# A change to a kernel

A Trainium2 kernel in Tile. Each change is traced through the code before it is run; then its result is given, and at the end why.

## The reference

~~~python
import numpy as np
import jax
import jax.numpy as jnp
def _softmax(x, axis=-1):
    return jax.nn.softmax(x, axis=axis)
def _gelu(x):
    return jax.nn.gelu(x, approximate=True)
def _silu(x):
    return jax.nn.silu(x)
def _sigmoid(x):
    return jax.nn.sigmoid(x)
def _layernorm(x, axis=-1, eps=1e-05):
    m = jnp.mean(x, axis=axis, keepdims=True)
    v = jnp.var(x, axis=axis, keepdims=True)
    return (x - m) / jnp.sqrt(v + eps)
def _scatter_add(tgt, idx, src, axis=0):
    return tgt.at[idx].add(src)
def _segment_sum(src, seg, n):
    return jax.ops.segment_sum(src, seg, n)
kernel_name = 'mk_gnn_ffn_d1_gnn_r8_071fa7'
def setup_inputs(seed: int=0):
    np.random.seed(seed)
    _w = jnp.asarray
    def _rec_inputs():
        import jax
        import jax.numpy as jnp
        _gk = jax.random.key(seed)
        x = -0.0003713 + 1 * jax.random.normal(jax.random.fold_in(_gk, 1), (6250, 256), jnp.float32)
        src = jax.random.randint(jax.random.fold_in(_gk, 2), (100000,), 0, 6250, jnp.int32)
        dst = jnp.minimum((6250 * jax.random.uniform(jax.random.fold_in(_gk, 3), (100000,)) ** 2.0).astype(jnp.int32), 49999)
        _o = jnp.argsort(dst, stable=True)
        src = src[_o]
        dst = dst[_o]
        edge_attr_96 = -4.21973e-05 + 0.999841 * jax.random.normal(jax.random.fold_in(_gk, 12), (100000, 96), jnp.float32)
        return (x, src, dst, edge_attr_96)
    x, src, dst, edge_attr_96 = _rec_inputs()
    def _L0_gnn_setup():
        import jax, jax.numpy as jnp
        import numpy as np
        N_NODES = 6250
        N_EDGES = 100000
        EDGE_F = 96
        NODE_F = 256
        GLOB_F = 64
        HIDDEN = 1024
        N_GRAPHS = 8
        MLP_IN = NODE_F + 3 * EDGE_F + GLOB_F
        key = jax.random.key(seed)
        ks = jax.random.split(key, 9)
        x = jax.random.normal(ks[0], (N_NODES, NODE_F), dtype=jnp.float32)
        edge_attr = jax.random.normal(ks[1], (N_EDGES, EDGE_F), dtype=jnp.float32)
        u = jax.random.normal(ks[2], (N_GRAPHS, GLOB_F), dtype=jnp.float32)
        W1 = jax.random.normal(ks[3], (MLP_IN, HIDDEN), dtype=jnp.float32) * (1.0 / np.sqrt(MLP_IN))
        b1 = jax.random.normal(ks[4], (HIDDEN,), dtype=jnp.float32) * 0.01
        W2 = jax.random.normal(ks[5], (HIDDEN, NODE_F), dtype=jnp.float32) * (1.0 / np.sqrt(HIDDEN))
        b2 = jax.random.normal(ks[6], (NODE_F,), dtype=jnp.float32) * 0.01
        edge_index = jax.random.randint(ks[7], (2, N_EDGES), 0, N_NODES, dtype=jnp.int64 if jax.config.jax_enable_x64 else jnp.int32)
        batch = jnp.sort(jax.random.randint(ks[8], (N_NODES,), 0, N_GRAPHS, dtype=jnp.int32))
        return {'x': x, 'edge_attr': edge_attr, 'u': u, 'W1': W1, 'b1': b1, 'W2': W2, 'b2': b2, 'edge_index': edge_index, 'batch': batch}
    _L0_gnn_all = _L0_gnn_setup()
    _L0_gnn_in = {k: v for k, v in _L0_gnn_all.items() if k in ('u', 'W1', 'b1', 'W2', 'b2')}
    del _L0_gnn_all
    def _L0_ffn_setup():
        import jax, jax.numpy as jnp
        import numpy as np
        B, S, H, F, E, K = (8, 512, 256, 512, 16, 2)
        EPS = 1e-05
        key = jax.random.key(seed)
        ks = jax.random.split(key, 9)
        sc = 0.02
        return {'x': jax.random.normal(ks[0], (B, S, H), dtype=jnp.float32), 'gate_w': jax.random.normal(ks[1], (H, E), dtype=jnp.float32) * sc, 'gate_b': jnp.zeros((E,), dtype=jnp.float32), 'w1': jax.random.normal(ks[2], (E, H, F), dtype=jnp.float32) * sc, 'b1': jnp.zeros((E, F), dtype=jnp.float32), 'w2': jax.random.normal(ks[3], (E, F, H), dtype=jnp.float32) * sc, 'b2': jnp.zeros((E, H), dtype=jnp.float32), 'gamma': jnp.ones((H,), dtype=jnp.float32), 'beta': jnp.zeros((H,), dtype=jnp.float32)}
    _L0_ffn_all = _L0_ffn_setup()
    _L0_ffn_in = {k: v for k, v in _L0_ffn_all.items() if k in ('gate_w', 'gate_b', 'w1', 'b1', 'w2', 'b2', 'gamma', 'beta')}
    del _L0_ffn_all
    return {'x': x, 'src': src, 'dst': dst, 'edge_attr_96': edge_attr_96, 'L0_gnn_u': _L0_gnn_in['u'], 'L0_gnn_W1': _L0_gnn_in['W1'], 'L0_gnn_b1': _L0_gnn_in['b1'], 'L0_gnn_W2': _L0_gnn_in['W2'], 'L0_gnn_b2': _L0_gnn_in['b2'], 'L0_ffn_gate_w': _L0_ffn_in['gate_w'], 'L0_ffn_gate_b': _L0_ffn_in['gate_b'], 'L0_ffn_w1': _L0_ffn_in['w1'], 'L0_ffn_b1': _L0_ffn_in['b1'], 'L0_ffn_w2': _L0_ffn_in['w2'], 'L0_ffn_b2': _L0_ffn_in['b2'], 'L0_ffn_gamma': _L0_ffn_in['gamma'], 'L0_ffn_beta': _L0_ffn_in['beta']}
def reference(x, src, dst, edge_attr_96, L0_gnn_u, L0_gnn_W1, L0_gnn_b1, L0_gnn_W2, L0_gnn_b2, L0_ffn_gate_w, L0_ffn_gate_b, L0_ffn_w1, L0_ffn_b1, L0_ffn_w2, L0_ffn_b2, L0_ffn_gamma, L0_ffn_beta):
    import jax
    import jax.numpy as jnp
    def _L0_gnn_ref(x, edge_attr, u, W1, b1, W2, b2, edge_index, batch):
        import jax, jax.numpy as jnp
        import numpy as np
        N_NODES = 6250
        N_EDGES = 100000
        EDGE_F = 96
        NODE_F = 256
        GLOB_F = 64
        HIDDEN = 1024
        N_GRAPHS = 8
        MLP_IN = NODE_F + 3 * EDGE_F + GLOB_F
        col = edge_index[1]
        n = x.shape[0]
        out1 = jax.ops.segment_sum(edge_attr, col, num_segments=n)
        cnt = jax.ops.segment_sum(jnp.ones((edge_attr.shape[0], 1), edge_attr.dtype), col, num_segments=n)
        out2 = jax.ops.segment_max(edge_attr, col, num_segments=n)
        out2 = jnp.where(cnt > 0, out2, jnp.zeros_like(out2))
        out3 = out1 / jnp.maximum(cnt, 1.0)
        h = jnp.concatenate([x, out1, out2, out3, u[batch]], axis=1)
        h = jax.nn.relu(h @ W1 + b1) @ W2 + b2
        return h + x
    def _L0_ffn_ref(x, gate_w, gate_b, w1, b1, w2, b2, gamma, beta):
        import jax, jax.numpy as jnp
        import numpy as np
        B, S, H, F, E, K = (8, 512, 256, 512, 16, 2)
        EPS = 1e-05
        gate_logits = x @ gate_w + gate_b
        topk_vals, topk_idx = jax.lax.top_k(gate_logits, K)
        topk_w = jax.nn.softmax(topk_vals, axis=-1)
        h = jax.nn.relu(jnp.einsum('bsh,ehf->bsef', x, w1) + b1)
        expert_out = jnp.einsum('bsef,efh->bseh', h, w2) + b2
        sel = jnp.take_along_axis(expert_out, topk_idx[:, :, :, None], axis=2)
        moe = jnp.sum(topk_w[..., None] * sel, axis=2)
        y = x + moe
        mu = jnp.mean(y, axis=-1, keepdims=True)
        var = jnp.var(y, axis=-1, keepdims=True)
        return (y - mu) / jnp.sqrt(var + EPS) * gamma + beta
    edge_index = jnp.stack([src, dst])
    batch0 = jnp.zeros((6250,), jnp.int32)
    x = x + _L0_gnn_ref(_layernorm(x, axis=-1), edge_attr_96, L0_gnn_u, L0_gnn_W1, L0_gnn_b1, L0_gnn_W2, L0_gnn_b2, edge_index, batch0)
    x = x + _L0_ffn_ref(_layernorm(x, axis=-1)[None], L0_ffn_gate_w, L0_ffn_gate_b, L0_ffn_w1, L0_ffn_b1, L0_ffn_w2, L0_ffn_b2, L0_ffn_gamma, L0_ffn_beta)[0]
    return x
_drawn_inputs = setup_inputs
def setup_inputs(seed=0):
    import zlib
    import numpy as np
    out = dict(_drawn_inputs(seed))
    spreads = {'L0_ffn_gate_b': (0.0, 0.384),
     'L0_ffn_b1': (0.0, 0.8),
     'L0_ffn_b2': (0.0, 0.367),
     'L0_ffn_gamma': (1.0, 0.2),
     'L0_ffn_beta': (0.0, 0.274)}
    factors = {'L0_gnn_b1': 8.0, 'L0_gnn_b2': 8.0, 'L0_ffn_w1': 3.094}
    for name, (base, spread) in spreads.items():
        noise = np.random.default_rng([zlib.crc32(name.encode()), seed]).standard_normal(out[name].shape)
        drawn = base * np.exp(spread * noise) if base else spread * noise
        out[name] = jnp.asarray(drawn.astype(out[name].dtype))
    for name, factor in factors.items():
        out[name] = (out[name] * factor).astype(out[name].dtype)
    return out
~~~

## The kernel

This version passes the check below. Parts that the changes do not touch are left out, as marked.

~~~python
from contextlib import ExitStack
import concourse.bass as bass
import concourse.tile as tile
from concourse import mybir
from concourse.bass import IndirectOffsetOnAxis, ds
from concourse.masks import make_identity
from concourse._compat import with_exitstack
F32 = mybir.dt.float32
BF16 = mybir.dt.bfloat16
I32 = mybir.dt.int32
U32 = mybir.dt.uint32
AF = mybir.ActivationFunctionType
OP = mybir.AluOpType
# ... lines 14 to 18 left out
RR = 8
GW = 2
WE = 20
JR = (6, 5, 5, 10, 21, 20, 28)
GR = (1, 1, 1, 2, 3, 2, 1)
JS = 3
KB = 250
GS = 4
# ... lines 27 to 30 left out
SLOTS = 12
SLOT = 4.6
IB = (1, 1, 1, 2, 3, 5)
# ... lines 34 to 54 left out
):
    nc = tc.nc
    N, D = x.shape
    E, EF = edge.shape
# ... lines 59 to 61 left out
    NT = N // P
# ... lines 63 to 65 left out
    HC = HID // 128
# ... lines 67 to 71 left out
    NB = (2 * N - NE) // SB + NE
    DR = D + 2
    NG = (NT + GS - 1) // GS
    ER = EP * sum(JR)
    REG = [(ER - EP * sum(JR[:c + 1]), j) for c, j in enumerate(JR)]
    N0 = NT - GS * (NG - 1)
    GRP = [(GS * (NG - 1 - g), GS * (NG - 1 - g) + (GS if g else N0)) for g in range(NG)]
    assert N == NT * P and E == EJ * P and ER % (E // 100) == 0 and NT % FS == 0 and GW + sum(GR) == NG and sum(IB) == NG
    assert NA <= -(-(2 * (N - P * GRP[-2][1]) - NE * (SB - 1)) // SB)
    assert NT <= GS * NE and wpack.shape[1] == WROW and D == DC * 128 and GF <= 128 and EF <= 128
    assert N0 == 2 and GW == 2 and WE <= RR * JS and P * GRP[GW - 1][0] <= EP * JR[0] <= ER // 2 and all(i == 1 for i in IB[:GW])
# ... lines 83 to 85 left out
    x1_d = dram.tile([N, D], F32, name="x1_d")
    xg_d = dram.tile([NE * N, DR], F32, name="xg_d")
    y_d = dram.tile([2 * N, D], F32, name="y_d")
# ... lines 89 to 92 left out
    nc.gpsimd.iota(row_i, pattern=[[1, 128]], base=0, channel_multiplier=0,
                   allow_small_or_imprecise_dtypes=True)
    part_i = const.tile([128, 1], F32, name="part_i")
    nc.gpsimd.iota(part_i, pattern=[[0, 1]], base=0, channel_multiplier=1,
# ... lines 97 to 102 left out
    nc.gpsimd.iota(node_i, pattern=[[P, NT]], base=0, channel_multiplier=1,
                   allow_small_or_imprecise_dtypes=True)
    place_i = const.tile([P, NT, 2], F32, name="place_i")
    nc.gpsimd.iota(place_i, pattern=[[P, NT], [N, 2]], base=0, channel_multiplier=1,
                   allow_small_or_imprecise_dtypes=True)
    erow = const.tile([P, NE], F32, name="erow")
    nc.gpsimd.iota(erow, pattern=[[N, NE]], base=0, channel_multiplier=0, allow_small_or_imprecise_dtypes=True)
    before = const.tile([128, 128], F32, name="before")
# ... lines 111 to 139 left out
    rawp = edges.enter_context(tc.tile_pool(name="raw", bufs=2, side="right"))
    chunks = []
    for c, j in enumerate(JR):
        k = -(-j // JS)
        cut = [j * i // k for i in range(k + 1)]
        chunks += [(c, cut[i], cut[i + 1] - cut[i]) for i in reversed(range(k))]
    raws = {}
    def load_edges(i):
        c, s, n = chunks[i]
        e0, J = REG[c]
        raw = rawp.tile([P, RR, JS, EF], F32, name="raw")
        src = edge[e0:e0 + EP * J].rearrange("(p r j) f -> p r j f", p=P, j=J)
        for o, i_ in halves(raw[:, :, :n], src[:, :, s:s + n]):
            nc.sync.dma_start(o.rearrange("p r j f -> p r (j f)"), i_.rearrange("p r j f -> p r (j f)"))
        raws[i] = raw
    rwp = edges.enter_context(tc.tile_pool(name="rw", bufs=2, side="right"))
    ix = edges.enter_context(tc.tile_pool(name="ix", bufs=1, side="right"))
    chp = edges.enter_context(tc.tile_pool(name="ch", bufs=1, side="right"))
# ... lines 158 to 160 left out
    ld = mlp.enter_context(tc.tile_pool(name="ld", bufs=2))
# ... lines 162 to 166 left out
    xrp = mlp.enter_context(tc.tile_pool(name="xr", bufs=1))
# ... lines 168 to 181 left out
    def load_all_ids():
        L = L100
        nc.vector.memset(ids100[:, L:], N)
# ... lines 185 to 201 left out
    def limits():
        nc.vector.tensor_scalar(low, part_i[:100], float(ER // L100), float(P * GRP[GW - 1][0]), op0=OP.is_equal, op1=OP.mult)
        nc.vector.memset(limit, 2.0 * N)
        at_p = ix.tile([100, 1], F32, name="at_p")
        for c in range(len(JR) - 1):
            lo, q = P * GRP[GW + sum(GR[:c + 1]) - 1][0], REG[c][0] // L100 - 1
            assert REG[c][0] % L100 == 0
            nc.vector.tensor_scalar(at_p, part_i[:100], float(q), float(lo - 2 * N), op0=OP.is_equal, op1=OP.mult)
            nc.vector.tensor_add(limit, limit, at_p)
    def check_order():
# ... lines 212 to 214 left out
        nc.vector.scalar_tensor_tensor(viol[:, 1, :], ids100[:, 0:L], float(P * GRP[GW - 1][0]), viol[:, 1, :],
                                       op0=OP.is_ge, op1=OP.mult)
    def check_fit():
        L = L100
        red = ix.tile([100, 3], F32, name="red")
        nc.vector.tensor_reduce(red[:, 0:1], viol.rearrange("p h k -> p (h k)"), AX.X, OP.max)
        nc.vector.tensor_tensor(red[:, 1:2], ids100[:, L - 1:L], limit, op=OP.is_ge)
        nc.vector.tensor_tensor(red[:, 2:3], ids100[:, 0:1], low, op=OP.is_lt)
        ps_v = eps.tile([P, 3], F32, name="ps")
        nc.tensor.matmul(ps_v, ones[:100, :P], red, start=True, stop=True)
        bad = ix.tile([P, 1], F32, name="bad")
        nc.vector.tensor_reduce(bad, ps_v, AX.X, OP.add)
        nc.vector.tensor_scalar(misfit, bad[0:1, :], 1.0, None, op0=OP.min)
        nc.vector.tensor_scalar(shift, bad[0:1, :], 1.0, float(EP * JR[0]), op0=OP.min, op1=OP.mult)
        nc.vector.tensor_scalar(nf, bad, 0.0, None, op0=OP.is_equal)
    prevs = {}
    stored = [False] * len(JR)
    def rows_of(c):
        n, r0 = EP * JR[c], EP * sum(JR[:c])
        if c:
            return rows_d[r0:r0 + n, :]
        if not away:
            away.append(nc.sync.value_load(shift[0:1, 0:1], min_val=0, max_val=n))
        return rows_d[ds(away[0], n), :]
    away = []
    def steps():
        for i, (c, s, n) in enumerate(chunks):
            e0, J = REG[c]
            if s + n == J:
                mark_runs(c)
                yield 1.5, False, None
            raw, prev = raws.pop(i), prevs.pop(c, None)
            rw = rwp.tile([P, RR, JS, 2 * EF], F32, name="rw")
            bcast = [P, RR, EF]
            for j in reversed(range(n)):
                x_j, su, mx = raw[:, :, j, :], rw[:, :, j, 0:EF], rw[:, :, j, EF:]
                if prev is None:
                    nc.scalar.copy(su, x_j)
                    nc.scalar.copy(mx, x_j)
                    prev = x_j, x_j
                else:
                    nc.vector.tensor_tensor(su, prev[0], keep[c][:, :, s + j, None].to_broadcast(bcast), op=OP.mult)
                    nc.vector.tensor_tensor(mx, prev[1], bar[c][:, :, s + j, None].to_broadcast(bcast), op=OP.min)
                    yield 1.9, False, None
                    nc.vector.tensor_tensor(su, su, x_j, op=OP.add)
                    nc.vector.tensor_tensor(mx, mx, x_j, op=OP.max)
                    prev = su, mx
                    if j:
                        yield 1.9, True, None
            prevs[c] = prev
            to = rows_of(c).rearrange("(p r j) f -> p r j f", p=P, j=J)
            for o, i_ in halves(to[:, :, s:s + n], rw[:, :, :n]):
                nc.sync.dma_start(o.rearrange("p r j f -> p r (j f)"), i_.rearrange("p r j f -> p r (j f)"))
            if i + 2 < len(chunks):
                load_edges(i + 2)
            yield 1.9, True, c if s == 0 else None
    clock = [-1]
    told = [-1]
    deferred = []
    def for_pe(fn):
        deferred.append((clock[0], fn))
    def tell_pe(now=False):
        while deferred and (now or deferred[0][0] < clock[0]):
            deferred.pop(0)[1]()
            told[0] = -1 if now else clock[0]
    def edge_stream():
        parts, of = [], 0
        def next_part():
            for cost in parts.pop(0)():
                yield cost
            stored[of] = not parts
        def ready():
            return not deferred and (clock[0] < 0 or told[0] < clock[0])
        for cost, whole, end in steps():
            yield cost
            if whole and parts and ready():
                yield from next_part()
            if end is not None:
                while parts:
                    tell_pe(True)
                    yield from next_part()
                parts, of = chain_runs(end), end
                yield from next_part()
        while parts:
            while not ready():
                yield None
            yield from next_part()
    chain = [None]
    def chain_runs(c):
        prev = prevs.pop(c)
        ct = chp.tile([P, RR, 2 * EF], F32, name="ct")
        kb, kp, kb2 = (chp.tile([P, RR], F32, name=nm) for nm in ("kbar", "kp", "kbar2"))
        def over_runs():
            nc.vector.tensor_scalar(kb, kall[:, c], 2.0, -1.0, op0=OP.mult, op1=OP.add)
            nc.vector.tensor_scalar(kb, kb, BIG, None, op0=OP.mult)
            nc.vector.tensor_tensor_scan(kp[:, ::-1], kall[:, c, ::-1], kall[:, c, ::-1], 1.0, op0=OP.mult, op1=OP.min)
            nc.vector.tensor_scalar(kb2, kp, 2.0, -1.0, op0=OP.mult, op1=OP.add)
            nc.vector.tensor_scalar(kb2, kb2, BIG, None, op0=OP.mult)
            run = tuple(a[:, RR - 1, :] for a in prev)
            for h in range(2):
                nc.scalar.copy(ct[:, RR - 1, h * EF:(h + 1) * EF], run[h])
            for r in reversed(range(RR - 1)):
                to = ct[:, r, 0:EF], ct[:, r, EF:]
                nc.vector.scalar_tensor_tensor(to[0], run[0], kall[:, c, r:r + 1], prev[0][:, r, :], op0=OP.mult, op1=OP.add)
# ... lines 319 to 386 left out
        nc.vector.tensor_scalar(before, row_i, part_i, None, op0=OP.is_gt)
# ... lines 388 to 390 left out
    def node_cols(b):
        g0 = sum(IB[:b])
        return GRP[g0 + IB[b] - 1][0], GRP[g0][1]
# ... lines 394 to 396 left out
    def take_blocks(a, z):
# ... lines 398 to 401 left out
        for t in reversed(range(a, z)):
            gbs_[t] = ix.tile([P, KB], I32, name="gb", bufs=5)
            nc.gpsimd.indirect_dma_start(out=gbs_[t], out_offset=None, in_=dst_b,
                                         in_offset=IndirectOffsetOnAxis(ap=blk_i[:, t:t + 1], axis=0))
# ... lines 406 to 420 left out
    def counts(b):
        a, z = node_cols(b)
        cols = slice(a, z)
        cnt = ix.tile([P, GS * max(IB)], F32, name="cnt")[:, 0:z - a]
# ... lines 425 to 427 left out
        nc.vector.tensor_scalar(rc_n[:, cols], cnt, 1.0, None, op0=OP.max)
        nc.vector.reciprocal(rc_n[:, cols], rc_n[:, cols])
        if b < GW:
            nc.vector.tensor_scalar(nw[:, a - W0:z - W0], ne_n[:, cols], nf, None, op0=OP.mult)
    W0 = GRP[GW - 1][0]
    nw = ix.tile([P, NT - W0], F32, name="nw")
    win_i = ix.tile([P, NT - W0], I32, name="win_i")
    flat = edge.rearrange("e f -> (e f)")[:, None]
    base = []
    def index_windows(g):
        a, z = GRP[g]
        n = z - a
        def tmp(name):
            return ix.tile([P, GS * max(IB)], F32, name=name)[:, 0:n]
        end, at_f, thr = tmp("end"), tmp("f"), tmp("m")
        nc.vector.tensor_copy(end, ends[g][:, :n])
        ends[g] = end
        nc.vector.tensor_scalar(at_f, end, float(-WE), 0.0, op0=OP.add, op1=OP.max)
        nc.vector.tensor_scalar(win_i[:, a - W0:z - W0], at_f, float(EF), None, op0=OP.mult)
        nc.vector.tensor_sub(thr, rp[:, a:z], at_f)
        G[g]["mk"] = mk = ix.tile([P, GS, 2, WE], F32, name="mk", bufs=2)
        nc.vector.tensor_tensor(mk[:, :n, 0], row_i[:P, None, 0:WE].to_broadcast([P, n, WE]),
                                thr[:, :, None].to_broadcast([P, n, WE]), op=OP.is_ge)
        nc.vector.tensor_scalar(mk[:, :n, 1], mk[:, :n, 0], 2.0, -1.0, op0=OP.mult, op1=OP.add)
        nc.vector.tensor_scalar(mk[:, :n, 1], mk[:, :n, 1], BIG, None, op0=OP.mult)
        G[g]["at"] = ld.tile([P, GS, 2 * EF], F32, name="at")
        G[g]["a3"] = wk.tile([P, GS, EF], F32, name="a3")
    def take_window(g, i, w):
        j = GRP[g][0] - W0 + i
        nc.gpsimd.indirect_dma_start(out=w.rearrange("p k f -> p (k f)"), out_offset=None, in_=flat,
                                     in_offset=IndirectOffsetOnAxis(ap=win_i[:, j:j + 1], axis=0))
        G[g].setdefault("win", []).append(w)
    def cut_window(g, i, k0, k1, to):
        to = cuts[to] if isinstance(to, int) else to
        for k in range(k0, k1):
            nc.scalar.activation(to[:, k, :], G[g]["win"][i][:, k, :], AF.Copy, scale=G[g]["mk"][:, i, 0, k:k + 1])
    def cut_window_2(g, i, k0, k1, to):
        nc.vector.tensor_tensor(to[:, k0:k1, :], G[g]["win"][i][:, k0:k1, :],
                                G[g]["mk"][:, i, 0, k0:k1, None].to_broadcast([P, k1 - k0, EF]), op=OP.mult)
    def over_window(w, out, op):
        n = WE
        while n > 1:
            h = n // 2
            o = out if n == 2 else w[:, 0:h, :]
            if n % 2:
                nc.vector.tensor_tensor(w[:, 0, :], w[:, 0, :], w[:, n - 1, :], op=op)
            nc.vector.tensor_tensor(o, w[:, 0:h, :] if n > 2 else w[:, 0, :], w[:, h:2 * h, :] if n > 2 else w[:, 1, :], op=op)
            n = h
    def sum_window(g, i, cut):
        over_window(cuts[cut], G[g]["at"][:, i, 0:EF], OP.add)
    def sum_window_2(g, i, cut):
        G[g].setdefault("pw", []).append(pOp.tile([P, D], F32, name="pO")[:, 0:EF])
        for k in range(WE):
            nc.tensor.matmul(G[g]["pw"][i], ident[:P, :P], cut[:, k, :], start=(k == 0), stop=(k == WE - 1))
    def max_window(g, i):
        w = G[g]["win"][i]
        nc.vector.tensor_tensor(w, w, G[g]["mk"][:, i, 1, :, None].to_broadcast([P, WE, EF]), op=OP.min)
        over_window(w, G[g]["at"][:, i, EF:], OP.max)
    def mask_window(g, i):
        gi = G[g]["at"][:, i, :]
        j = GRP[g][0] - W0 + i
        parts = [(gi, gi, base[0][:, j, :])]
        if "pw" in G[g]:
            parts = [(gi[:, 0:EF], G[g]["pw"][i], base[0][:, j, 0:EF]), (gi[:, EF:], gi[:, EF:], base[0][:, j, EF:])]
        for o, v, b in parts:
            nc.vector.scalar_tensor_tensor(o, v, nw[:, j:j + 1], b, op0=OP.mult, op1=OP.add)
    def mean_window(g, i):
        t = GRP[g][0] + i
        nc.scalar.activation(G[g]["a3"][:, i, :], G[g]["at"][:, i, 0:EF], AF.Copy, scale=rc_n[:, t:t + 1])
    def index_nodes(b):
        a, z = node_cols(b)
        n = z - a
        cols = slice(a, z)
        c = region[sum(IB[:b + 1]) - 1]
        def tmp(name, dt=F32):
            return ix.tile([P, GS * max(IB)], dt, name=name)[:, 0:n]
        end = tmp("end")
        nc.vector.tensor_copy(end, ends[b][:, :n])
        ends[b] = end
        f, e0, J, q0, m = tmp("f"), tmp("e0"), tmp("J"), tmp("q0"), tmp("m")
        nc.vector.tensor_scalar(f, rp[:, cols], float(E - 1), None, op0=OP.min)
        nc.vector.memset(e0, float(REG[0][0]))
        nc.vector.memset(J, float(JR[0]))
        nc.vector.memset(q0, 0.0)
        for k in range(1, c + 1):
            nc.vector.tensor_scalar(m, f, float(REG[k - 1][0]), None, op0=OP.is_lt)
            for t, d in ((e0, REG[k][0] - REG[k - 1][0]), (J, JR[k] - JR[k - 1]), (q0, EP)):
                nc.vector.scalar_tensor_tensor(t, m, float(d), t, op0=OP.mult, op1=OP.add)
        q, q_i, rj = tmp("q"), tmp("q_i", I32), tmp("rj")
        nc.vector.reciprocal(rj, J)
        nc.vector.tensor_sub(q, f, e0)
        nc.vector.scalar_tensor_tensor(q, q, 0.5, rj, op0=OP.add, op1=OP.mult)
        nc.vector.tensor_scalar(q, q, -0.5, None, op0=OP.add)
        nc.vector.tensor_copy(q_i, q)
        nc.vector.tensor_copy(q, q_i)
        nc.vector.tensor_scalar(q, q, 1.0, None, op0=OP.add)
        nc.vector.tensor_mul(m, q, J)
        nc.vector.tensor_add(m, m, e0)
        nc.vector.scalar_tensor_tensor(cross[:, cols], end, nf, m, op0=OP.mult, op1=OP.is_gt)
        nc.vector.tensor_scalar(gate_m[:, cols], cross[:, cols], 2.0, -1.0, op0=OP.mult, op1=OP.add)
        nc.vector.tensor_scalar(gate_m[:, cols], gate_m[:, cols], BIG, None, op0=OP.mult)
        nc.vector.tensor_scalar(m, q, float(EP), -2.0 * EP, op0=OP.is_equal, op1=OP.mult)
        nc.vector.tensor_add(q, q, m)
        nc.vector.tensor_add(q, q, q0)
        nc.vector.tensor_scalar(next_i[:, cols], q, nf, 0.0, op0=OP.mult, op1=OP.max)
        nc.vector.scalar_tensor_tensor(m, e0, -2.0, f, op0=OP.mult, op1=OP.add)
        nc.vector.scalar_tensor_tensor(m, J, float(-EP), m, op0=OP.mult, op1=OP.add)
        nc.vector.tensor_scalar(m, m, float(ER), None, op0=OP.add)
        nc.vector.tensor_sub(m, m, node_i[:, cols])
        nc.vector.scalar_tensor_tensor(first_i[:, cols], m, nf, node_i[:, cols], op0=OP.mult, op1=OP.add)
    G = [{} for _ in GRP]
    def take_x(g):
# ... lines 540 to 576 left out
    def take_edges(c, g, i):
        t = GRP[g][0] + i
        if i == 0:
            G[g]["at"] = ld.tile([P, GS, 2 * EF], F32, name="at")
            G[g]["a3"] = wk.tile([P, GS, EF], F32, name="a3")
        nc.gpsimd.indirect_dma_start(out=G[g]["at"][:, i, :], out_offset=None,
                                     in_=rows_d[0:EP * sum(JR[:c + 1]), :],
                                     in_offset=IndirectOffsetOnAxis(ap=first_i[:, t:t + 1], axis=0))
    def take_carry(c, g, i):
        t = GRP[g][0] + i
        cg = ga.tile([P, 2 * EF], F32, name="cg")
        nc.gpsimd.indirect_dma_start(out=cg, out_offset=None, in_=carry_d[0:EP * (c + 1), :],
                                     in_offset=IndirectOffsetOnAxis(ap=next_i[:, t:t + 1], axis=0))
        G[g].setdefault("cg", []).append(cg)
    def join_edges(g, i):
        t, gi, cg = GRP[g][0] + i, G[g]["at"][:, i, :], G[g]["cg"][i]
        nc.vector.scalar_tensor_tensor(gi[:, 0:EF], cg[:, 0:EF], cross[:, t:t + 1], gi[:, 0:EF],
                                       op0=OP.mult, op1=OP.add)
        nc.vector.scalar_tensor_tensor(gi[:, EF:], cg[:, EF:], gate_m[:, t:t + 1], gi[:, EF:],
                                       op0=OP.min, op1=OP.max)
    def mask_edges(g, i):
        t, gi = GRP[g][0] + i, G[g]["at"][:, i, :]
        nc.scalar.activation(gi, gi, AF.Copy, scale=ne_n[:, t:t + 1])
        nc.scalar.activation(G[g]["a3"][:, i, :], gi[:, 0:EF], AF.Copy, scale=rc_n[:, t:t + 1])
    def turn(g, k):
# ... lines 602 to 606 left out
        for i in range(n):
            if k < DC:
                src = G[g]["xn"][:, i, k * 128:(k + 1) * 128]
            else:
                src = G[g]["a3"][:, i, :] if k == DC + 2 else G[g]["at"][:, i, (k - DC) * EF:(k - DC + 1) * EF]
# ... lines 612 to 720 left out
    def send(g, i):
        for k in range(2):
            d = nc.gpsimd.indirect_dma_start(out=xg_d[:, :],
                                             out_offset=IndirectOffsetOnAxis(ap=G[g]["pos"][:, i, k:k + 1], axis=0),
                                             in_=G[g]["xr"][:, i, k, :], in_offset=None)
# ... lines 726 to 728 left out
    MB = {"x1": 0}
    def open_experts():
# ... lines 731 to 734 left out
        for nm, bufs in (("tb", 1), ("wp", 3), ("xg", 4), ("bk", 3)):
            MB[nm] = pools.enter_context(tc.tile_pool(name=nm, bufs=bufs, side="right"))
        tb = MB["tb"]
        MB["half"] = half = tb.tile([128, 2], F32, name="half_i")
        nc.gpsimd.iota(half, pattern=[[1, 2]], base=0, channel_multiplier=2, allow_small_or_imprecise_dtypes=True)
# ... lines 740 to 763 left out
    def table_full():
# ... lines 765 to 776 left out
        nc.vector.scalar_tensor_tensor(er[:n, 1:2], er[:n, 0:1], float(N), jc[:n], op0=OP.mult, op1=OP.add)
# ... lines 778 to 784 left out
    def table_rest():
# ... lines 786 to 809 left out
        nc.vector.scalar_tensor_tensor(er[:, 1:2], er[:, 0:1], float(N), jc, op0=OP.mult, op1=OP.add)
# ... lines 811 to 835 left out
    def load_block(b):
        tab, j = (MB["tab_a"], b) if b < NA else (MB["tab"], b - NA)
        e = nc.sync.value_load(tab[0:1, 0, j:j + 1], min_val=0, max_val=NE - 1)
        r = nc.sync.value_load(tab[0:1, 1, j:j + 1], min_val=0, max_val=NE * N - SB)
# ... lines 840 to 842 left out
        nc.sync.dma_start(wt, wpack[ds(e * 128, 128), :])
        BL[b]["eb"] = eb = MB["wp"].tile([128, D], F32, name="eb")
        nc.sync.dma_start(eb, eb2[ds(e, 1), :].to_broadcast([128, D]))
    def turn_block(b):
        xb = BL[b]["xb"]
        pX = pTp.tile([128, DC, 2, 128], F32, name="pT")
        for k in range(DC):
            for h in range(2):
                nc.tensor.transpose(pX[:, k, h, :], xb[:, h, k * 128:(k + 1) * 128], ident)
        BL[b]["xT"] = xT = MB["bk"].tile([128, DC, SB], F32, name="xT")
        nc.vector.tensor_copy(xT, pX.rearrange("p k h r -> p k (h r)"))
        BL[b]["to"] = to_i = MB["xg"].tile([128, 2], I32, name="to_i")
        nc.vector.tensor_tensor(xb[:, :, 0:D], xb[:, :, 0:D], BL[b]["eb"][:, None, :].to_broadcast([128, 2, D]), op=OP.add)
        if b < NA:
            nc.vector.tensor_copy(to_i, xb[:, :, D + 1])
        else:
            far = MB["xg"].tile([128, 2], F32, name="far")
            nc.vector.tensor_scalar(far, MB["half"], MB["seen"][:, b - NA:b - NA + 1], float(2 * N), op0=OP.is_lt, op1=OP.mult)
            nc.vector.tensor_tensor(to_i, xb[:, :, D + 1], far, op=OP.add)
    def run_block(b, end):
        xT, wt, xb = (BL[b][nm] for nm in ("xT", "wt", "xb"))
        hb = MB["bk"].tile([128, FC, SB], F32, name="hb")
        pB = [pHp.tile([128, 2, SB], F32, name="pH") for _ in range(FC // 2)]
        for half in range(2):
            for i in range(FC // 2):
                m = 2 * i + half
                for k in range(DC):
                    nc.tensor.matmul(pB[i][:, half, :], wt[:, k * FF + m * 128:k * FF + (m + 1) * 128], xT[:, k, :],
                                     start=(k == 0), stop=(k == DC - 1))
                bias = wt[:, B1O + m:B1O + m + 1]
                if half:
                    nc.vector.tensor_scalar(hb[:, m, :], pB[i][:, 1, :], bias, 0.0, op0=OP.add, op1=OP.max)
                else:
                    nc.scalar.activation(hb[:, m, :], pB[i][:, 0, :], AF.Relu, bias=bias)
            if half == 0 and b + 1 < end:
                turn_block(b + 1)
        pY = pOp.tile([128, 2, D], F32, name="pO")
        order = [2 * i + half for half in range(2) for i in range(FC // 2)]
        for h in range(2):
            for m in order:
                nc.tensor.matmul(pY[:, h, :], hb[:, m, h * 128:(h + 1) * 128], wt[:, W2O + m * D:W2O + (m + 1) * D],
                                 start=(m == order[0]), stop=(m == order[-1]))
        yb = MB["bk"].tile([128, 2, D], F32, name="yb")
        nc.vector.tensor_tensor(yb, pY, xb[:, :, 0:D], op=OP.add)
        for h in range(2):
            nc.scalar.activation(yb[:, h, :], yb[:, h, :], AF.Copy, scale=xb[:, h, D:D + 1])
            d = nc.gpsimd.indirect_dma_start(out=y_d[:, :],
                                             out_offset=IndirectOffsetOnAxis(ap=BL[b]["to"][:, h:h + 1], axis=0),
                                             in_=yb[:, h, :], in_offset=None, bounds_check=2 * N - 1, oob_is_err=False)
            tc.declare_no_dep(d.ins, group="back", reason="each row has a place of its own")
            tc.add_to_no_dep_group("back", d.ins)
            nc.gpsimd.memset(gap, 0.0)
        if b + 3 < end:
            load_block(b + 3)
    tasks = []
    def at_slot(T, fn, *a, cost=0.0):
        tasks.append((T, len(tasks), fn, a, cost))
    stream = edge_stream()
    cuts = []
    def edges_until(c):
        while not stored[c]:
            tell_pe(True)
            next(stream, None)
    def run_edges(us):
        while us > 0:
            tell_pe(True)
            us -= next(stream) or 0.0
    region = [None] * GW + [c for c, k in enumerate(GR) for _ in range(k)]
    for g, (a, z) in enumerate(GRP):
        B, n = SLOTS * g, z - a
        for m in range(HC):
            at_slot(B + m, hidden, g, m)
        for i in range(n):
            at_slot(B + HC + i, output, g, i)
    for g, (a, z) in enumerate(GRP):
        B, n = SLOTS * g, z - a
        if g:
            if g > 1:
                at_slot(max(0, B - 20), take_x, g)
                at_slot(B - 14, stats_x, g, 0, cost=1.2)
                at_slot(B - 13, stats_x, g, 1, cost=1.2)
            at_slot(B - 11, root_x, g)
            at_slot(B - 10, scale_x, g, cost=0.5)
            at_slot(B - 9, norm_x, g)
            for i in range(n):
                if g >= GW:
                    late = 3 if g == GW else 0
                    at_slot(B - 10 + late + i // 2, take_edges, region[g], g, i)
                    at_slot(B - 9 + late + i // 2, take_carry, region[g], g, i)
                else:
                    for h in range(2):
                        at_slot(2 * i + h, cut_window, g, i, h * WE // 2, (h + 1) * WE // 2, i % 2)
                    at_slot(2 * i + 2, sum_window, g, i, i % 2, cost=2.5)
                    at_slot(2 * i + 2, max_window, g, i, cost=4.7)
                    at_slot(2 * i + 2, mask_window, g, i, cost=0.4)
                    at_slot(2 * i + 4, mean_window, g, i)
            at_slot(B - 7, keep_x, g)
            for k in range(DC):
                at_slot(B - 6 + k, turn, g, k)
            for i in range(n if g >= GW else 0):
                at_slot(B - (4 if g == GW else 6) + i // 2, join_edges, g, i, cost=0.6)
                at_slot(B - (4 if g == GW else 5) + i // 2, mask_edges, g, i)
            for k in range(DC, DC + 3):
                at_slot(B - 3 + k - DC + (1 if g == GW and k < DC + 2 else 0), turn, g, k)
        for i in range(n):
            at_slot(B + HC + 1 + i, residual, g, i, cost=1.1)
        early = GS - n
        at_slot(B + SLOTS + 1 - early, root_b, g)
        at_slot(B + SLOTS + 2 - early, scale_b, g, cost=0.3)
        at_slot(B + SLOTS + 3, norm_b, g)
        for k in range(DC):
            at_slot(B + SLOTS + 4 + k, turn_b, g, k)
        at_slot(B + SLOTS + 6, logits, g)
        at_slot(B + SLOTS + 7, choose, g, cost=2.2)
        at_slot(B + SLOTS + 8, rank, g, cost=1.3)
        at_slot(B + SLOTS + 9, rank_2, g)
        at_slot(B + SLOTS + 10, place, g, cost=1.5)
        for i in range(n):
            at_slot(B + SLOTS + 11 + i // 2, send, g, i)
    T = SLOTS * (NG - 3) + 21
    at_slot(T, open_experts)
    at_slot(T, count_full)
    at_slot(T + 1, table_full)
    at_slot(T + 3, table_full_2)
    for b in range(3):
        at_slot(T + 4 + b, load_block, b)
    T = SLOTS * (NG - 1) + HC + GRP[-1][1] - GRP[-1][0]
    at_slot(T, turn_block, 0)
    for b in range(NA):
        at_slot(T + 1.6 * b, run_block, b, NB)
    at_slot(T + 13, count_all)
    at_slot(T + 14, table_rest)
    at_slot(T + 15, table_rest_2)
    at_slot(T + 16, open_x1)
    assert 1.6 * (NA - 3) > 16
    for b in range(GW, len(IB)):
        a, z = node_cols(b)
        U = max(0, SLOTS * (sum(IB[:b]) - 1) - 10 - (z - a))
        for i, t in enumerate(reversed(range(a, z))):
            at_slot(U + i, find_block, t)
            at_slot(U + i + GS + 3, find_edge, t)
        for t0 in range(z - GS, a - GS, -GS):
            t1 = t0 + GS
            at_slot(U + z - t1 + GS, take_blocks, max(t0, a), t1, cost=0.5)
        T = max(0, SLOTS * sum(IB[:b]) - 12)
        at_slot(T, bounds, b, cost=0.4)
        at_slot(T + 1, index_nodes, b, cost=4.0)
        at_slot(T + 1, counts, b, cost=1.0)
    def fill_rows():
        nc.vector.memset(fill[:, D + 1:], float(2 * N))
        for h in range(SB // 128):
            nc.gpsimd.dma_start(xg_d.rearrange("(e n) d -> n e d", n=N)[h * 128:(h + 1) * 128],
                                fill[:, None, :].to_broadcast([128, NE, DR]))
    at_slot(7, fill_rows)
    def loads_1():
        take_x(0)
        nc.sync.dma_start(w1x, w1[0:D].rearrange("(k p) h -> p k h", p=128))
        nc.sync.dma_start(w1a, w1[D:D + 3 * EF].rearrange("(k p) h -> p k h", p=EF))
        take_x(1)
        load_ids(0)
    def loads_2():
        nc.gpsimd.dma_start(w1u, w1[D + 3 * EF:D + 3 * EF + GF])
        nc.gpsimd.dma_start(u0, u[0:1].rearrange("a g -> g a"))
        nc.gpsimd.dma_start(b1c, b1.rearrange("(k p) -> p k", p=128))
    def loads_3():
        nc.sync.dma_start(b2b, bass.AP(tensor=b2.tensor, offset=b2.offset, ap=[[0, P], [1, D]]))
        nc.sync.dma_start(gws, gate_w.rearrange("(k p) e -> p k e", p=128))
        nc.sync.dma_start(gbs, bass.AP(tensor=gate_b.tensor, offset=gate_b.offset, ap=[[0, P], [1, NE]]))
    def global_part():
        ps_u = eps.tile([128, HC], F32, name="ps")
        for m in range(HC):
            nc.tensor.matmul(ps_u[:, m:m + 1], w1u[:, m * 128:(m + 1) * 128], u0, start=True, stop=True)
        nc.vector.tensor_add(c1, ps_u, b1c)
    def windows_of(t, n):
        t = t.rearrange("p r j f -> p (r j f)")
        return [t[:, h * WE * EF:(h + 1) * WE * EF].rearrange("p (k f) -> p k f", f=EF) for h in range(n)]
    a, z = GRP[0]
    a1, z1 = GRP[1]
    base.append(chp.tile([P, RR, 2 * EF], F32, name="ct").rearrange("p r f -> p (r f)")[:, 0:(NT - W0) * 2 * EF]
                .rearrange("p (t f) -> p t f", f=2 * EF))
    w1u = wk.tile([P, GS, D], F32, name="xn", bufs=1).rearrange("p i d -> p (i d)")[:GF, 0:HID]
    cut_x = windows_of(xrp.tile([P, GS, 2, DR], F32, name="xr"), 1)[0]
    cut_w = w2s[:P].rearrange("p k d -> p (k d)")[:, 0:WE * EF].rearrange("p (k f) -> p k f", f=EF)
    with tc.manual_schedule():
        load_all_ids()
        loads_1()
        nc.gpsimd.memset(base[0], 0.0)
        loads_2()
        more_constants()
        limits()
        nc.scalar.copy(gap, eps_t[0:1])
        nc.vector.memset(fill, 0.0)
        block_starts()
# ... lines 1036 to 1057 left out
    with tc.If(bad_v != 0):
# ... lines 1059 to 1064 left out
        for lo in range(0, N, NC):
# ... lines 1066 to 1068 left out
            with tc.For_i(0, EJ, 1) as i:
                nc.vector.memset(et[:, EF:], 1.0)
                nc.sync.dma_start(et[:, 0:EF], edge[ds(i * P, P), :])
                nc.sync.dma_start(dt_, dst_v[ds(i, 1), :])
                pt = pTp.tile([128, GS * P], F32, name="pT")[:EF + 1, :P]
                nc.tensor.transpose(pt, et, ident[:P, :P])
                nc.vector.tensor_scalar(df, dt_, float(-lo), None, op0=OP.add)
                nc.vector.tensor_scalar(far, df, 0.0, float(2 * N), op0=OP.is_lt, op1=OP.mult)
                nc.vector.tensor_add(df, df, far)
                nc.vector.tensor_scalar(dt_, df, float(NC), None, op0=OP.min)
                with tc.For_i(0, P, 5) as j0:
                    for j in range(5):
                        v = nc.vector.value_load(dt_[0:1, ds(j0 + j, 1)], min_val=0, max_val=NC)
                        for h, op in ((0, OP.add), (1, OP.max)):
                            nc.vector.tensor_tensor(acc[h][:, ds(v, 1)], acc[h][:, ds(v, 1)], pt[:, ds(j0 + j, 1)], op=op)
            for n0 in range(0, min(NC, N - lo), P):
                n = min(P, NC - n0, N - lo - n0)
                po = pOp.tile([P, D], F32, name="pO")
                for h in range(2):
                    nc.tensor.transpose(po[:n, h * (EF + 1):(h + 1) * (EF + 1)], acc[h][:, n0:n0 + n],
                                        ident[:EF + 1, :EF + 1])
                nc.scalar.copy(ob[:n].rearrange("p h f -> p (h f)"), po[:n, 0:2 * (EF + 1)])
                nc.sync.dma_start(rows_d[lo + n0:lo + n0 + n, :].rearrange("p (h f) -> p h f", h=2), ob[:n, :, 0:EF])
                for t in range((lo + n0) // P, (lo + n0 + n - 1) // P + 1):
                    q0, q1 = max(lo + n0, t * P), min(lo + n0 + n, (t + 1) * P)
                    nc.sync.dma_start(cnt_f[q0 - t * P:q1 - t * P, t:t + 1], ob[q0 - lo - n0:q1 - lo - n0, 0, EF:])
        nc.sync.dma_start(base[0], rows_d[W0 * P:NT * P].rearrange("(i p) f -> p i f", p=P))
        nc.vector.tensor_scalar(nw, cnt_f[:, W0:], 1.0, None, op0=OP.min)
        for t in range(NT - W0):
            nc.vector.tensor_scalar(base[0][:, t, :], base[0][:, t, :], nw[:, t:t + 1], None, op0=OP.mult)
    with tc.manual_schedule():
        counts(0)
        for c in range(1, len(JR)):
            load_ids(c)
        for k in range(DC):
            turn(0, k)
        for t in reversed(range(a1, z1)):
            find_edge(t)
        bounds(1)
        for i in range(z - a):
            cut = (cut_w, cut_x)[i]
            cut_window_2(0, i, WE // 2, WE, cut)
            cut_window(0, i, 0, WE // 2, cut)
            if i == 0:
                index_windows(1)
                for h in range(2):
                    for w in windows_of(rwp.tile([P, RR, JS, 2 * EF], F32, name="rw"), 2):
                        take_window(1, len(G[1].get("win", [])), w)
        for i in range(z - a):
            sum_window_2(0, i, (cut_w, cut_x)[i])
            max_window(0, i)
            mask_window(0, i)
            mean_window(0, i)
        counts(1)
        nc.sync.dma_start(w2s, w2.rearrange("(k p) d -> p k d", p=128))
        for k in range(DC, DC + 3):
            turn(0, k)
        cuts += [cut_x, windows_of(rawp.tile([P, RR, JS, EF], F32, name="raw"), 1)[0]]
        keep_x(0)
        load_edges(0)
        stats_x(1, 0)
        stats_x(1, 1)
        at_slot(SLOTS * (GW - 1) - 4, load_edges, 1)
        tasks.sort(key=lambda t: t[:2])
        T, credit = 0, SLOT
        clock[0] = 0
        for slot, _, fn, args, cost in tasks:
            while slot > T:
                tell_pe()
                while credit > 0 and T >= SLOTS * (GW - 1) - 3:
                    cost_e = next(stream, None)
                    if cost_e is None:
                        break
                    credit -= cost_e
                g = min(T // SLOTS, NG - 1)
                T, credit = T + 1, min(credit, 0.0) + SLOT * (GRP[g][1] - GRP[g][0]) / GS
                clock[0] = T
            if fn is take_edges:
                edges_until(args[0])
            fn(*args)
            credit -= cost
        for b in range(NA, NS):
            run_block(b, NS)
            if b % 3 == 0 and b // 3 - NA // 3 - 1 <= NT // FS:
                load_x1()
    with tc.If(nc.values_load(MB["more"][0:1, 0:1]) != 0):
        with tc.manual_schedule():
            for b in range(NS, min(NB, NS + 3)):
                load_block(b)
            turn_block(NS)
            for b in range(NS, NB):
                run_block(b, NB)
    MB["pools"].close()
    banks.close()
    X1, gmb, btb = MB["X1"], MB["gmb"], MB["btb"]
    with tc.tile_pool(name="yl", bufs=4) as yl, tc.tile_pool(name="ft", bufs=3) as ft, \
            tc.tile_pool(name="fm", bufs=FS + 2) as fm, tc.manual_schedule():
        ys, outs, sums = {}, {}, {}
        def load_y(t0):
            ys[t0] = [yl.tile([P, FS, D], F32, name="yk%d" % k) for k in range(2)]
            for k in range(2):
                for o, i in halves(ys[t0][k], y_d[k * N + t0 * P:k * N + (t0 + FS) * P].rearrange("(i p) d -> p i d", p=P)):
# ... lines 1171 to 1206 left out
def kernel(x, src, dst, edge_attr_96, L0_gnn_u, L0_gnn_W1, L0_gnn_b1, L0_gnn_W2, L0_gnn_b2,
# ... lines 1208 to 1227 left out
    for name, a in given.items():
        a = _np.ascontiguousarray(a)
        arrays[f"in_{name}_dram"] = a
        args.append(nc.dram_tensor(f"in_{name}_dram", a.shape, _mybir.dt.from_np(a.dtype), kind="ExternalInput").ap())
    args.append(nc.dram_tensor("out_0_dram", _np.shape(x), _mybir.dt.float32, kind="ExternalOutput").ap())
# ... lines 1233 to 1236 left out
~~~

## The check

Each version is built for the chip and then run in the instruction-level simulator with its race detector on. The run must end, and the outputs must be finite and agree with the reference within bounds. A version can fail by a data race, a semaphore race, a deadlock, NaN or inf, wrong values, a read of memory that it has not written, or a refusal by the build. The simulator fills memory that was never written with NaN and refuses most reads of bytes that still belong to an earlier tile. Tile gives a tile its slot at its first write; tiles of one tag take their slots in the order in which the code first writes them, while other ready work may be reordered; a deadlock over slots is found when the kernel is built. The race detector takes semaphore waits and drains, with what follows from them, as order. Queue order serves between TensorE's matmuls and transposes, except in the row-tile case below; on another engine it does not order a compute instruction's write after an earlier compute instruction's read, whatever the distance. It also counts as data races, when nothing orders them, two engines on one PSUM bank and 32-partition quadrant, reads included; two matmuls from different row tiles of one tiling mode into one bank and quadrant; and two Pool instructions in which different Q7 cores both read or both write the same 16 partitions, the cores being counted from each operand's start partition. A wait on an engine's compute instruction covers its earlier compute instructions. Most reads of SBUF or PSUM bytes last written under another tensor's name are refused, padding included.

## Change 1, to the kernel above

~~~diff
--- before.py
+++ after.py
@@ -888,7 +888,7 @@
             nc.scalar.activation(yb[:, h, :], yb[:, h, :], AF.Copy, scale=xb[:, h, D:D + 1])
             d = nc.gpsimd.indirect_dma_start(out=y_d[:, :],
                                              out_offset=IndirectOffsetOnAxis(ap=BL[b]["to"][:, h:h + 1], axis=0),
-                                             in_=yb[:, h, :], in_offset=None, bounds_check=2 * N - 1, oob_is_err=False)
+                                             in_=yb[:, h, :], in_offset=None, bounds_check=2 * N - 1, oob_is_err=False, compute_op=OP.add)
             tc.declare_no_dep(d.ins, group="back", reason="each row has a place of its own")
             tc.add_to_no_dep_group("back", d.ins)
             nc.gpsimd.memset(gap, 0.0)
~~~

### Trace

1. The diff has one hunk, in `run_block`. The scatter of `yb[:, h, :]` into `y_d` gains `compute_op=OP.add`, so a plain indirect write becomes an accumulate into DRAM. It touches `y_d` ([2N, D] F32), index tile `BL[b]["to"]`, and the no-dep group "back". No tile, tag, PSUM bank or shape changes.

2. Legality. The DMA is issued on `nc.gpsimd`, so it is SWDGE. The Trainium skill's DMA page ties per-element accumulate to SWDGE and lists indirect scatter with accumulate-add as a form that exists. Source `yb` is F32 in SBUF and the destination `y_d` is F32 in DRAM, so there is no cast. The operands bring no refusal. Whether the builder takes `bounds_check` together with `compute_op` is not stated in the printed lines.

3. What the accumulate reads. Before the change each row of `y_d` was only written. Now the new value is old row plus `yb` row, so the old row has to be defined. The question is who writes `y_d` before the first `run_block`.

4. Writers of `y_d` in the printed lines: `y_d = dram.tile([2 * N, D], F32, name="y_d")` allocates it. `fill_rows` writes `xg_d`, not `y_d`: `nc.gpsimd.dma_start(xg_d.rearrange(...), fill[:, None, :]...)`. `fill` holds zeros with `2 * N` in the last column. The fallback branch under `tc.If(bad_v != 0)` writes `rows_d` and `cnt_f`. `send` writes `xg_d`. The only printed write to `y_d` is the scatter itself, and `load_y` reads it afterwards.

5. Could an omitted line zero `y_d`? The passing version has no use for such zeros: each of the 2N places is covered by one pair (token, choice), as the reason "each row has a place of its own" says, and padding rows carry place `2 * N`, which `bounds_check=2 * N - 1` drops. The omitted lines 89 to 92 follow the DRAM tiles and precede an iota on `row_i`; they are not shown, and nothing printed points to a 12500 x 256 fill. The diff adds no initialisation.

6. First trip by hand: N = 6250, so 2N = 12500 rows. Block 0, h = 0: 128 rows of `yb`, indices from column D+1 of `xb` copied to `to_i`. Take place 37. Memory at `y_d[37]` has never been written, so it holds NaN. NaN + yb = NaN is stored, unless the simulator refuses the read itself. h = 1 and a middle block meet other fresh rows with the same result. In the last block, any rows that are not dropped meet fresh rows as well.

7. Duplicates and races. Could two scatters now lose an addition? Places are distinct per real row, because `place_i` has pattern `[[P, NT], [N, 2]]` with channel multiplier 1, giving node + k*N. Inside one DMA the valid indices do not repeat. Blocks can overlap: rows past an expert's count carry the fill's 2N, and for blocks after `NA` the `far` term adds 2N to rows beyond `seen`. That leaves each place used once. The "back" group removes order between scatters, but disjoint rows do not need it; an accumulate's read-modify-write over separate rows meets no other write. Whether the race detector resolves indirect rows individually is the same question for the reads as for the former writes, and the Trainium skill does not say.

8. Does the NaN reach the output or stop earlier? `load_y` loads `y_d[k * N + t0 * P : ...]` into `yk0` and `yk1`; these are the expert outputs added into the final sum, so every node row carries NaN. Two labels are possible: a read of memory never written, or NaN on the way. The stated rule is that the simulator fills unwritten memory with NaN; refusal is stated for bytes belonging to an earlier tile or last written under another name. `y_d` is a DRAM tile of its own name with no earlier tenant shown, so no refusal follows from that rule. The accumulate then produces NaN, which shows up either when the DMA result is made or at the next load.

9. Weighing. The missing initial value of `y_d` is met on every schedule, at the first scatter of block 0. The race suspicion is weak, as the places are disjoint. The builder's acceptance of the combination remains slightly open. The forecast is NaN, first met at the accumulate into the unwritten `y_d`; the reading as an uninitialised access is the nearest alternative.

Verdict before the run: it produces NaN or inf (chance of passing: 3 in 100).

### Result

The version produced NaN or inf.

~~~text
NonfiniteError: y_d_61 has 102400 nan elements, 100%
~~~

## Trying a fix

Steps 3 to 6 found this fault: `compute_op=OP.add` adds to `y_d` rows that nothing initialised. The message names `y_d_61`, that DRAM tile; its 102400 elements equal 400 rows of D = 256, all NaN. A zero base before the first scatter is missing.

~~~diff
--- before.py
+++ after.py
@@ -994,4 +994,7 @@
             nc.gpsimd.dma_start(xg_d.rearrange("(e n) d -> n e d", n=N)[h * 128:(h + 1) * 128],
                                 fill[:, None, :].to_broadcast([128, NE, DR]))
+        for r in range(0, 2 * N, 10 * P):
+            nc.gpsimd.dma_start(y_d[r:r + 10 * P].rearrange("(a p) d -> p a d", p=P),
+                                fill[:P, None, 0:D].to_broadcast([P, 10, D]))
     at_slot(7, fill_rows)
     def loads_1():
~~~

`fill[:P, None, 0:D]` is zero, and ten DMAs of 1250 rows cover all 12500 rows of `y_d`. They stay outside the group "back", so the first scatter waits for them. No tile or slot is added, and each DMA has fewer rows than the existing 2048-row fills. The remaining risks are how the race detector treats the accumulates' reads within that group, and a place repeated in surplus blocks. Both look less likely than a pass. Chance of passing: 77 in 100.

The patched version passed the check.

The run confirms that the accumulate works once the ten DMAs in `fill_rows` zero all 12500 rows of `y_d`; the forecast's two doubts, the detector inside the group "back" and a repeated place, did not show. The patch cures the fault and keeps `compute_op=OP.add`, at the price of ten more DMAs on the Pool queue. The patched version was not run on a chip.

## Why change 1 failed

The deciding rule is the check's NaN fill of unwritten memory, together with the code: an accumulate reads its destination, and NaN plus any value of `yb` is NaN. Before the change, the scatter overwrote each row and never used its old content, so `y_d` needed no initial value.

A chip would be harmed too (not run). The Trainium skill's DMA page says an accumulate reads its destination and writes it later, so stale DRAM contents would enter the results, perhaps as finite wrong values.

The trace in hindsight. Steps 3, 4 and 6 decided it.

Step 7 is false in these two clauses. "rows past an expert's count carry the fill's 2N": `fill_rows` covers only rows 0 to 255 of each expert's 6250. "the `far` term adds 2N to rows beyond `seen`": `op0=OP.is_lt` adds 12500 to rows whose index is below `seen`. Neither touches the cause.

Step 5 rested on left-out lines to rule out a zeroing of `y_d`; the 100% NaN, and the pass of the patched version once zeros are written, settle that doubt. The first result also settles step 2's doubt, since the build accepted `bounds_check` with `compute_op`, and step 8's, since NaN was reported, not a refused read. The pass shows that the race detector reported no race among these accumulates; it does not show whether the detector resolves indirect rows one by one, which step 7 asked.

To carry over. When a scatter to DRAM becomes an accumulate, look for the line that initialises every destination row before the first add; a buffer that was only overwritten before usually has none.
